# A change to a kernel

A Trainium2 kernel in raw Bass for eight cores. Each change is traced through the code before it is run; then its result is given, and at the end why.

## The inputs

From the reference program:

~~~python
kernel_name = 'mk_vit_tower_d2_tok_img768_r4_a6e4ff'
~~~

The reference program's inputs, by name, type and shape, before any split over the cores:

~~~text
x: float32 [32, 3, 96, 96]
L0_tok_W: float32 [192, 3, 16, 16]
L0_tok_b: float32 [192]
L0_attn_w_qkv: float32 [192, 576]
L0_attn_tab_vk: float32 [30, 16]
L0_attn_tab_hk: float32 [30, 16]
L0_attn_tab_vv: float32 [30, 16]
L0_attn_tab_hv: float32 [30, 16]
L0_attn_w_proj: float32 [192, 192]
L0_attn_b_proj: float32 [192]
L0_ffn_P: float32 [8, 192, 16]
L0_ffn_C: float32 [8, 64, 16]
L0_ffn_W1: float32 [8, 64, 16, 32]
L0_ffn_b1: float32 [8, 64, 32]
L0_ffn_W2: float32 [8, 64, 32, 16]
L0_ffn_b2: float32 [8, 64, 16]
L0_ffn_G1: float32 [128, 64]
L0_ffn_g1b: float32 [64]
L0_ffn_G2: float32 [64, 192]
L0_ffn_g2b: float32 [192]
L1_attn_norm_scale: float32 [192]
L1_attn_norm_bias: float32 [192]
L1_attn_W_attn: float32 [192, 576]
L1_attn_b_attn: float32 [576]
L1_attn_W_proj: float32 [192, 192]
L1_attn_b_proj: float32 [192]
L1_attn_sinks: float32 [12]
L1_attn_rezero: float32 [1]
L1_ffn_w_in: float32 [1024, 192]
L1_ffn_g_in: float32 [192]
L1_ffn_w_out: float32 [192, 512]
L1_ffn_g_out: float32 [512]
~~~

## The kernel

This version passes the check below. Parts that the changes do not touch are left out, as marked.

~~~python
import concourse.bass as bass
from concourse import mybir
from contextlib import ExitStack
F32, BF16 = mybir.dt.float32, mybir.dt.bfloat16
ACT, ALU, AX = mybir.ActivationFunctionType, mybir.AluOpType, mybir.AxisListType
CORES = 8
ALL_IMAGES, SIDE, PATCH = 32, 96, 16
IMAGES = ALL_IMAGES // CORES
GRID = SIDE // PATCH
TOK = GRID * GRID
NT = IMAGES * TOK
PER = 2
GROUPS = IMAGES // PER
GT = PER * TOK
E = 192
EC = E // 2
HEADS, HD = 12, 16
HP = 32
HG = HEADS // 4
QW = 64
NTW = (IMAGES - 1) * TOK + QW
PK = 3 * PATCH * PATCH // 128
ROWS, COLS = 7, 5
S_, R_, M_, H_, TOPK, G_ = 8, 16, 64, 32, 4, 64
CH = M_ * H_ // 128
UNITS = S_ * CH
HU = UNITS // 2
HELD = 96
W1_COLS = M_ * H_ + S_ * M_ * H_ // (S_ * R_)
EBLK = M_ // 32
FF = 512
LN_EPS, RMS_EPS, Q_EPS = 1e-5, 1e-6, 1e-5
NEG, TAKEN, SENTINEL = -1e30, -1e38, -3e38
ROUND = 1.5 * 2.0 ** 23
W_PARTS, Z_PARTS = (0, 1, 0, 1, 0, 2), (0, 0, 1, 1, 2, 0)
PRODUCTS = len(W_PARTS)
BIAS_ROW = R_ * PRODUCTS
STACK = BIAS_ROW + 3
MAIN, QUAD = 128, 32
LEFT = NT - MAIN
HALVES = 2
HH = S_ // HALVES
VH = HH + 1
W1_CHUNKS = 4
W_CHUNKS, W_CHUNK, W_FROM, W_AT = 4, 512, 8, 11
def spread(ap, axis, n):
    ap = ap.unsqueeze(axis)
    shape = list(ap.shape)
    shape[axis] = n
    return ap.to_broadcast(shape)
def group(p):
    return slice(p * GT, (p + 1) * GT)
def images(ap):
    return ap.rearrange("p (b t) -> p b t", t=TOK)
def out_quadrant(j):
    return 2 * (j % 2) + j // 2
def position_classes(ap):
    v = images(ap)
    grid = v[:, :, 1:TOK].rearrange("p b (r c) -> p b r c", c=COLS)
    return ([grid[:, :, r, :] for r in range(ROWS)] + [grid[:, :, :, c] for c in range(COLS)] + [v[:, :, 0:1]])
CLASSES = ROWS + COLS + 1
KEY_SLOTS = ROWS + 1
class LayerNorm:
    def __init__(self, nc, tag, sem, sb, ps, banks, ident, eps, src, xnT, scale=None, bias=None):
        self.eps = eps
        self.nc, self.ps, self.banks, self.ident, self.src, self.xnT = nc, ps, banks, ident, src, xnT
        self.scale, self.bias = scale, bias
        self.stats, self.mean_var = sb(f"{tag}_stats", [GT, GROUPS, 6]), sb(f"{tag}_mean_var", [GT, GROUPS, 2])
        self.rstd, self.xn = sb(f"{tag}_rstd", [GT, GROUPS]), sb(f"{tag}_xn", [GT, GROUPS, E])
        self.steps, self.rooted, self.inverted, self.normed = (sem(f"{tag}_{n}") for n in
                                                               ("steps", "rooted", "inverted", "normed"))
        self.turned, self.copied = sem(f"{tag}_turned"), sem(f"{tag}_copied")
    def token_stats(self, dve, ready, p):
        dve.wait_ge(ready, p + 1)
        self.nc.vector.bn_stats(self.stats[:, p, :], self.src[:, p, :]).then_inc(self.steps, 1)
    def token_mean_var(self, dve, p):
        dve.wait_ge(self.steps, 2 * p + 1)
        self.nc.vector.bn_aggr(self.mean_var[:, p, :], self.stats[:, p, :]).then_inc(self.steps, 1)
    def normalise(self, dve, p):
        dve.wait_ge(self.rooted, p + 1)
        self.nc.vector.reciprocal(self.rstd[:, p:p + 1], self.rstd[:, p:p + 1]).then_inc(self.inverted, 1)
        dve.wait_ge(self.inverted, p + 1)
        self.nc.vector.tensor_scalar(self.xn[:, p, :], self.src[:, p, :], self.mean_var[:, p, 0:1],
                                     self.rstd[:, p:p + 1], ALU.subtract, ALU.mult).then_inc(self.normed, 1)
    def vector(self, dve, ready, make):
        make(0)
        self.token_stats(dve, ready, 0)
        make(1)
        self.token_mean_var(dve, 0)
        dve.wait_ge(self.steps, 2)
        self.token_stats(dve, ready, 1)
        self.token_mean_var(dve, 1)
        for p in range(GROUPS):
            self.normalise(dve, p)
    def vector_one_by_one(self, dve, ready, make):
        for p in range(GROUPS):
            make(p)
            self.token_stats(dve, ready, p)
            self.token_mean_var(dve, p)
        for p in range(GROUPS):
            self.normalise(dve, p)
    def scalar_roots(self, act):
        for p in range(GROUPS):
            act.wait_ge(self.steps, 2 * p + 2)
            self.nc.scalar.activation(self.rstd[:, p:p + 1], self.mean_var[:, p, 1:2], ACT.Sqrt,
                                      bias=self.eps).then_inc(self.rooted, 1)
    def tensor(self, pe, p):
        pe.wait_ge(self.normed, p + 1)
        for a in range(2):
            last = self.nc.tensor.transpose(self.ps[0:EC, self.banks[p], a * GT:(a + 1) * GT],
                                            self.xn[:, p, a * EC:(a + 1) * EC], self.ident[0:GT, 0:GT])
        last.then_inc(self.turned, 1)
    def turned_rows(self, p):
        return self.ps[0:EC, self.banks[p], 0:2 * GT].rearrange("e (a t) -> e a t", a=2)
    def scalar(self, act, p):
        act.wait_ge(self.turned, p + 1)
        turned = self.turned_rows(p)
        if self.scale is None:
            self.nc.scalar.copy(self.xnT[0:EC, :, group(p)], turned).then_inc(self.copied, 1)
        else:
            for a in range(2):
                last = self.nc.scalar.activation(self.xnT[0:EC, a, group(p)], turned[:, a, :], ACT.Identity,
                                                 scale=self.scale[:, a:a + 1], bias=self.bias[:, a:a + 1])
            last.then_inc(self.copied, 1)
    def vector_out(self, dve, p):
        dve.wait_ge(self.turned, p + 1)
        for a in range(2):
            last = self.nc.vector.tensor_scalar(self.xnT[0:EC, a, group(p)], self.turned_rows(p)[:, a, :],
                                                self.scale[:, a:a + 1], self.bias[:, a:a + 1], ALU.mult, ALU.add)
        last.then_inc(self.copied, 1)
    def await_tokens(self, eng):
        eng.wait_ge(self.copied, GROUPS)
class Attention:
    GROUP_COLS = 128
    TURNED = ((4, 5), (7, 6))
    SUMS = ((0, 1), (2, 3))
    def __init__(self, nc, tag, sem, sb, ps, ident, QT, KT, va, UT, start, rows, sinks=None):
        self.nc, self.ps, self.ident, self.QT, self.KT, self.va, self.UT = nc, ps, ident, QT, KT, va, UT
        self.start, self.sinks = start, sinks
        self.keys = TOK if sinks is None else TOK + 1
        self.per = 1 if sinks is None else 2
        self.probs = [sb(f"{tag}_probs{p}", [128, HEADS * QW]) for p in range(GROUPS)]
        self.pt = [sb(f"{tag}_probs_by_key{p}", [128, HEADS // 2, 128]) for p in range(GROUPS)]
        self.top, self.den = sb(f"{tag}_row_max", [128, GROUPS, HEADS]), sb(f"{tag}_row_sum", [128, GROUPS, HEADS])
        self.inverse = sb(f"{tag}_sums_inverse", [128, GROUPS, HEADS])
        self.share, self.share_ready = sb(f"{tag}_share", [128, GROUPS, HG, 4, rows]), sem(f"{tag}_share")
        self.spread_done = sem(f"{tag}_shares_spread")
        self.cleared, self.scored, self.shifted = sem(f"{tag}_cleared"), sem(f"{tag}_scored"), sem(f"{tag}_shifted")
        self.steps, self.exp_ready = sem(f"{tag}_softmax_steps"), sem(f"{tag}_exp")
        self.turned, self.summed = sem(f"{tag}_turned"), sem(f"{tag}_summed")
        self.turned_copied = [sem(f"{tag}_turned_copied{p}") for p in range(GROUPS)]
        self.sums_copied = [sem(f"{tag}_sums_copied{p}") for p in range(GROUPS)] if sinks is None else None
        self.n = 0
    def gpsimd(self, pool):
        for p in range(GROUPS):
            self.nc.gpsimd.memset(self.probs[p][:, :].rearrange("q (h x) -> q h x", x=QW)[:, :, self.keys:QW],
                                  0.0).then_inc(self.cleared, 1)
        if self.sinks is not None:
            self.nc.gpsimd.memset(self.share[:, :, :, :, HD:], 0.0).then_inc(self.cleared, 1)
    def scores(self, pe, p):
        cols = p * self.GROUP_COLS
        if self.start is not None:
            for j in range(4):
                self.nc.tensor.matmul(self.ps[:, j, cols:cols + HG * TOK], self.start[0], self.start[1], start=True,
                                      stop=False, skip_group_check=True)
        for g in range(HG):
            for bb in range(PER):
                at = g * NT + (p * PER + bb) * TOK
                for j in range(4):
                    last = self.nc.tensor.matmul(
                        self.ps[QW * bb:QW * bb + TOK, j, cols + g * TOK:cols + (g + 1) * TOK],
                        self.QT[HP * j:HP * (j + 1), at:at + TOK], self.KT[HP * j:HP * (j + 1), at:at + TOK],
                        start=self.start is None, stop=True, skip_group_check=True)
        last.then_inc(self.scored, 1)
    def turn(self, pe, p):
        pe.wait_ge(self.cleared, GROUPS)
        pe.wait_ge(self.exp_ready, p + 1)
        for n in range(HEADS // 2):
            pair = self.probs[p][:, n * 128:(n + 1) * 128]
            out = self.ps[:, self.TURNED[p][n // 4], n % 4 * 128:(n % 4 + 1) * 128]
            last = self.nc.tensor.transpose(out, pair, self.ident[:, :])
            if n == 3:
                last.then_inc(self.turned, 1)
        last.then_inc(self.turned, 1)
    def weighted_sums(self, pe, p):
        pe.wait_ge(self.shifted, self.per * GROUPS)
        pe.wait_ge(self.turned_copied[p], 2)
        for g in range(HG):
            for bb in range(PER):
                for j in range(4):
                    row, jj, quad = QW * (j % 2), j // 2, HP * out_quadrant(j)
                    at = g * GT + bb * TOK
                    out = self.ps[quad:quad + HP, self.SUMS[p][j % 2], at:at + TOK]
                    last = self.nc.tensor.matmul(out, self.va[row:row + TOK, p * PER + bb, 2 * g + jj, :],
                                                 self.pt[p][row:row + TOK, 2 * g + jj, QW * bb:QW * bb + TOK],
                                                 start=True, stop=True)
        last.then_inc(self.summed, 1)
    def spread_shares(self, pe, p, out):
        pe.wait_ge(self.share_ready, p + 1)
        queries = self.ident[:, :].rearrange("q (b x) -> q b x", x=QW)[:, :, 0:TOK]
        for g in range(HG):
            last = self.nc.tensor.matmul(images(out(g)), self.share[:, p, g, :, :].rearrange("q j d -> q (j d)"), queries,
                                         start=True, stop=True)
        last.then_inc(self.spread_done, 1)
    def by_head(self, ap):
        return ap.rearrange("q (j g) -> q j g", j=4)
    def scores_of(self, p):
        cols = p * self.GROUP_COLS
        return self.ps[:, 0:4, cols:cols + HG * TOK].rearrange("q j (g k) -> q j g k", g=HG)
    def probs_of(self, p):
        return self.probs[p][:, :].rearrange("q (g j x) -> q j g x", j=4, g=HG)
    def shift(self, dve, p):
        nc, top = self.nc, self.top[:, p, :]
        dve.wait_ge(self.scored, GROUPS)
        nc.vector.reduce_max(self.by_head(top), self.scores_of(p), AX.X).then_inc(self.steps, 1)
        self.n += 1
        dve.wait_ge(self.steps, self.n)
        if self.sinks is not None:
            nc.vector.tensor_tensor(top, top, self.sinks[:, :], ALU.max).then_inc(self.steps, 1)
            self.n += 1
            dve.wait_ge(self.steps, self.n)
        nc.vector.tensor_tensor(self.probs_of(p)[:, :, :, 0:TOK], self.scores_of(p), spread(self.by_head(top), 3, TOK),
                                ALU.subtract).then_inc(self.shifted, 1)
        if self.sinks is not None:
            nc.vector.tensor_tensor(self.probs_of(p)[:, :, :, TOK], self.by_head(self.sinks), self.by_head(top),
                                    ALU.subtract).then_inc(self.shifted, 1)
    def scalar_exp(self, act, p):
        act.wait_ge(self.shifted, self.per * (p + 1))
        part = self.probs[p][:, :].rearrange("q (h x) -> q h x", x=QW)[:, :, 0:self.keys]
        self.nc.scalar.activation(part, part, ACT.Exp).then_inc(self.exp_ready, 1)
    def sum_up(self, dve, p):
        dve.wait_ge(self.exp_ready, p + 1)
        self.nc.vector.reduce_sum(self.by_head(self.den[:, p, :]), self.probs_of(p)[:, :, :, 0:self.keys], AX.X).then_inc(
            self.steps, 1)
        self.n += 1
        dve.wait_ge(self.steps, self.n)
        self.nc.vector.reciprocal(self.inverse[:, p, :].rearrange("q (g odd jj) -> q g jj odd", g=HG, odd=2),
                                  self.den[:, p, :].rearrange("q (jj odd g) -> q g jj odd", g=HG, odd=2)).then_inc(
            self.steps, 1)
        self.n += 1
        dve.wait_ge(self.steps, self.n)
        if self.sinks is not None:
            dve.wait_ge(self.cleared, GROUPS + 1)
        self.nc.vector.tensor_copy(self.share[:, p, :, :, 0:HD].rearrange("q g j d -> q (g j) d"),
                                   spread(self.inverse[:, p, :], 2, HD)).then_inc(self.share_ready, 1)
    def copy_turned(self, eng, copy, p, half):
        eng.wait_ge(self.turned, 2 * p + half + 1)
        first, last = 4 * half, (4, HEADS // 2)[half]
        copy(self.pt[p][:, first:last, :].rearrange("k n q -> k (n q)"),
             self.ps[:, self.TURNED[p][half], 0:(last - first) * 128]).then_inc(self.turned_copied[p], 1)
    def copy_sums(self, eng, copy, p, half):
        eng.wait_ge(self.summed, p + 1)
        rows = slice(64 * half, 64 * (half + 1))
        copy(self.UT[rows, :, group(p)], self.ps[rows, self.SUMS[p][half], 0:HG * GT].rearrange(
            "f (g q) -> f g q", g=HG)).then_inc(self.sums_copied[p], 1)
    def await_sums(self, eng, p):
        eng.wait_ge(self.sums_copied[p], 2)
def free_size(shape):
    n = 1
    for k in shape[1:]:
        n *= k
    return n
PACKS = {
# ... lines 264 to 276 left out
X_LOADS = [(0, 1), (1, 2), (2, 4), (4, PK)]
EARLY_PACKS = ("w1", "qkv0", "places0", "keys0", "sums0")
def program(nc, ins, shapes, ins_types, out):
    with ExitStack() as ctx:
        def sem(name):
            return ctx.enter_context(nc.semaphore(name))
        def allocator(stack):
            return lambda name, shape, dt=F32: stack.enter_context(nc.sbuf_tensor(name, shape, dt))
        sb, opening, closing = allocator(ctx), ExitStack(), ExitStack()
        early, late = allocator(opening), allocator(closing)
        ps = ctx.enter_context(nc.psum_tensor("banks", [128, 8, 512], F32))
        held, tiles, loaded = {}, {}, {}
# ... lines 289 to 307 left out
        def load(eng, pack):
            for tile, src in tiles[pack]:
                eng.dma_start(tile[:], src).then_inc(loaded[pack], 16)
        def await_pack(eng, pack):
            eng.wait_ge(loaded[pack], 16 * len(tiles[pack]))
# ... lines 313 to 315 left out
        ident = held["ident"]
# ... lines 317 to 321 left out
        w_sums, all_ones = sb("w_sums", [128, 2, W_CHUNKS]), sb("all_ones", [128, 128])
# ... lines 323 to 337 left out
        WT = S_ // 2
# ... lines 339 to 367 left out
        base_ready, k0_ready, v0_ready = sem("q0_scaled"), sem("k0_ready"), sem("v0_ready")
# ... lines 369 to 375 left out
        attn0 = Attention(nc, "a0", sem, early, ps, ident, QT0, KT0, va0, UT0, None, HD)
        opening.close()
        ctx.enter_context(closing)
        W = M_ + TOPK
# ... lines 380 to 383 left out
        w_rest = late("weight_rest", [128, HALVES, VH * M_])
        w_parts = late("weight_parts", [128, HALVES, VH * EBLK, 3, 32], BF16)
        xnT2 = late("xnT2_and_ones", [EC + 1, 2, NTW])
        QT1, KT1 = late("QT1", [128, HG * NT]), late("KT1", [128, HG * NT])
        k1_roped = late("k1_roped_parts", [128, HG * NT])
        va1 = late("va1", [128, IMAGES, HEADS // 2, HP])
        norm2 = LayerNorm(nc, "ln2", sem, late, ps, (3, 4), ident, held["eps"][0:GT, 0:1], h2, xnT2[:, :, 0:NT], held["norm_scale"],
                          held["norm_bias"])
        attn1 = Attention(nc, "a1", sem, late, ps, ident, QT1, KT1, va1, None,
                          (held["identb"][:, :], held["mask1"][:, :]), HP, held["sinks"])
        hiding = ExitStack()
        hidden = allocator(hiding)("hidden", [128, HELD * NT])
        q1_done, k1_done, v1_done = sem("q1_product"), sem("k1_product"), sem("v1_product")
        q1_ready, k1_parts, k1_folded, k1_ready, v1_ready = (sem("q1_ready"), sem("k1_parts"), sem("k1_folded"),
                                                             sem("k1_ready"), sem("v1_ready"))
        out1_done = sem("out1_product")
        hiding.close()
        OT1, share1 = late("OT1", [128, HG, NT]), late("share1", [128, GROUPS, HG * GT])
        share1_ready, o1_ready = sem("share1_ready"), sem("o1_ready")
# ... lines 403 to 422 left out
        def head_columns(bank, rows=128):
            return ps[0:rows, bank, 0:HG * NT]
        def q_of_group(ap, p):
            return ap.rearrange("f (g b t) -> f g b t", g=HG, t=TOK)[:, :, PER * p:PER * (p + 1), :]
        def unit(u):
            half, rest = divmod(u, HU)
            row, rest = divmod(rest, EBLK * HH)
            blk, j = divmod(rest, HH)
            return half, j, row + 8 * blk, row
        def triple(t):
            return range(3 * t, min(3 * t + 3, UNITS))
        TRIPLES = -(-UNITS // 3)
        def sextet(i):
            return range(6 * i, min(6 * i + 6, UNITS))
        SEXTETS = -(-UNITS // 6)
        def at_unit(u):
            return u % HELD * NT
        def triples_of(i):
            return (sextet(i)[-1]) // 3 + 1
        def turned_parts(bank):
            return ps[0:96, bank, :].bitcast(BF16)[:, 0:VH * MAIN].rearrange("m (j t) -> m j t", t=MAIN)
        def turned_weights(bank):
            return ps[:, bank, VH * MAIN // 2:VH * MAIN // 2 + NT]
        WEIGHT_CHUNKS = [(k, c) for k, n in enumerate((2 * 2 * FF, 4 * E)) for c in range(-(-n // W_CHUNK))]
        def weight_totals():
            return ps[:, pair_of_sextet(W_AT), 512 - 2 * W_CHUNKS:512]
        def stay_warm(n, bank):
            for _ in range(n):
                nc.tensor.matmul(ps[:, bank, :], zeros[:, 0:128], zeros[:, :], start=True, stop=True)
        HALF = HH * M_
        SBANK = (6, 7)
        PAIR = (3, 5)
        ROUTE1 = 4
        def pair_of_half(h):
            return PAIR[(0, 1 + ROUTE1)[h] % 2]
        def pair_of_sextet(i):
            return PAIR[(1 + i if i < ROUTE1 else 2 + i) % 2]
        def by_block(ap):
            return ap.rearrange("t (n m) -> t n m", m=32)
        def weights_flat(h):
            return by_block(ex[:, h, :, :].rearrange("t s m -> t (s m)"))
        def cut_weights(eng, ops, h):
            parts, left = w_parts[:, h, :, :, :], by_block(w_rest[:, h, :])
            eng.wait_ge(weighed, h + 1)
            ops.tensor_copy(parts[:, :, 0, :], weights_flat(h)).then_inc(w_cut[h], 1)
            eng.wait_ge(w_cut[h], 1)
            ops.tensor_tensor(left, weights_flat(h), parts[:, :, 0, :], ALU.subtract).then_inc(w_cut[h], 1)
            eng.wait_ge(w_cut[h], 2)
            ops.tensor_copy(parts[:, :, 1, :], left).then_inc(w_cut[h], 1)
            eng.wait_ge(w_cut[h], 3)
            ops.tensor_tensor(parts[:, :, 2, :], left, parts[:, :, 1, :], ALU.subtract).then_inc(w_cut[h], 1)
        def copy_parts(copy, h, blk):
            own = g_stack[:, HH * (EBLK * h + blk):HH * (EBLK * h + blk + 1), :]
            parts = turned_parts(pair_of_half(h) + blk)
            copy(own[:, :, 0:MAIN], parts[:, 0:HH, :]).then_inc(g_copied[h], 1)
            copy(own[:, :, MAIN:NT], parts[:, HH, :].rearrange("m (j t) -> m j t", t=QUAD)[:, :, 0:LEFT]).then_inc(
                g_copied[h], 1)
        def preload(function, column):
            nc.scalar.activation(act_junk[0:1, column:column + 1], zeros[0:1, 0:1], function)
        VBANK = 6
        def bank_bf16(rows, bank, width):
            return ps[0:rows, bank, :].bitcast(BF16)[:, 0:width]
        def load_x(eng, k):
            lo, hi = X_LOADS[k]
            eng.dma_start(emb[:, lo:hi, :], ins["emb"][:, lo:hi, :]).then_inc(emb_loaded[k], 16)
        with nc.Block() as block:
# ... lines 489 to 495 left out
                def part_stacked(n):
                    sp.wait_ge(w1_cut, (1, 3, 4)[n])
                    for k, part in enumerate(W_PARTS):
                        if part == n:
                            sp.dma_start(w_stack[k:BIAS_ROW:PRODUCTS, :, :],
                                         w1_parts[n][:, 0:M_ * H_]).then_inc(w1_stacked, 16)
                    sp.dma_start(w_stack[BIAS_ROW + n:BIAS_ROW + n + 1, :, :],
                                 w1_parts[n][:, M_ * H_:W1_COLS]).then_inc(w1_stacked, 16)
# ... lines 504 to 515 left out
            def _(pe):
# ... lines 517 to 532 left out
                stay_warm(4, 7)
                pe.wait_ge(norm0.steps, 4)
                stay_warm(4, 7)
                await_pack(pe, "first")
# ... lines 537 to 551 left out
                def values(xnT, step, w, done):
                    for b in range(IMAGES):
                        for odd in range(2):
                            for a in range(2):
                                last = nc.tensor.matmul(
                                    ps[QW * odd:QW * (odd + 1), VBANK, b * EC:(b + 1) * EC], xnT[:, a, b * step:b * step + QW],
                                    w[:, a, odd * EC:(odd + 1) * EC], start=a == 0, stop=a == 1)
                    last.then_inc(done, 1)
                def by_classes(matrices, src, bank, done):
                    out = head_columns(bank, matrices.shape[2])
                    for n, (cols, to) in enumerate(zip(position_classes(src), position_classes(out))):
                        last = nc.tensor.matmul(to, matrices[:, n, :], cols, start=n == 0, stop=n == CLASSES - 1,
                                                skip_group_check=True)
                    last.then_inc(done, 1)
# ... lines 566 to 575 left out
                            if i == len(sides[side]) - 1:
                                last.then_inc((q0_classed, q0_by_column)[side], 1)
                stay_warm(3, 2)
                pe.wait_ge(k0_ready, 1)
                pe.wait_ge(q0_ready, 1)
                attn0.scores(pe, 0)
                pe.wait_ge(q0_ready, 2)
                attn0.scores(pe, 1)
                values(xnT0, TOK, held["wv0"], v0_done)
                pe.wait_ge(attn0.shifted, 1)
                stay_warm(2, 7)
                attn0.turn(pe, 0)
                stay_warm(2, 7)
                pe.wait_ge(v0_ready, 1)
                attn0.turn(pe, 1)
                for p in range(GROUPS):
                    attn0.weighted_sums(pe, p)
                    stay_warm(2, (4, 7)[p])
                for p in range(GROUPS):
                    attn0.spread_shares(pe, p, lambda g: ps[0:4 * HD, 4, g * NT + p * GT:g * NT + (p + 1) * GT])
                await_pack(pe, "sums0")
                for p in range(GROUPS):
                    attn0.await_sums(pe, p)
                by_classes(held["value_classes"], UT0[:, :, :].rearrange("p g t -> p (g t)"), 0, o0_classed)
                def project_out(p, w, src, done):
                    for g in range(HG):
                        last = nc.tensor.matmul(ps[0:GT, 1 + p, 0:E], src[:, g, group(p)], w[:, g, :], start=g == 0,
                                                stop=g == HG - 1)
                    last.then_inc(done, 1)
# ... lines 605 to 644 left out
                            last = nc.tensor.transpose(to[:, j, :], parts, held["identb"][:, :])
# ... lines 646 to 663 left out
                def first(t):
                    if t == 2:
                        pe.wait_ge(z_copied, 2)
                    if t >= 3:
                        pe.wait_ge(gelu_done, t - 2)
                    for u in triple(t):
                        half, j, c, _ = unit(u)
                        s = HH * half + j
                        last = nc.tensor.matmul(ps[:, t % 3, (u % 3) * NT:(u % 3 + 1) * NT],
                                                w_stack[:, s, c * 128:(c + 1) * 128], z_stack[:, s, :], start=True,
                                                stop=True)
                    last.then_inc(h_done, 1)
                def spread_weights(i):
# ... lines 677 to 682 left out
                    if i >= 2 and i != ROUTE1 + 1:
                        pe.wait_ge(mult_done, i - 1 if i < ROUTE1 else i if i == ROUTE1 else i - 1)
                    if i == W_AT:
                        pe.wait_ge(w_measured, len(WEIGHT_CHUNKS))
# ... lines 687 to 750 left out
                for p in range(GROUPS):
                    nc.tensor.matmul(ps[0:GT, 1 + p, 0:E], gated[:, group(p)], held["G2"][:, :], start=True,
                                     stop=True).then_inc(g2_done, 1)
                stay_warm(11, 7)
                for p in range(GROUPS):
# ... lines 756 to 759 left out
                for bank, w, done in ((5, "wk1", k1_done), (6, "wq1", q1_done)):
                    for g in range(HG):
                        for a in range(2):
                            last = nc.tensor.matmul(ps[:, bank, g * NT:(g + 1) * NT], held[w][:, a, g, :],
                                                    xnT2[:, a, 0:NT], start=a == 0, stop=a == 1)
                    last.then_inc(done, 1)
                pe.wait_ge(k1_parts, 1)
                nc.tensor.matmul(head_columns(4), held["fold"][:, :], k1_roped[:, :], start=True, stop=True).then_inc(
                    k1_folded, 1)
                stay_warm(3, 7)
                pe.wait_ge(q1_ready, 1)
                pe.wait_ge(k1_ready, 1)
                attn1.scores(pe, 0)
                attn1.scores(pe, 1)
                values(xnT2, TOK, held["wv1"], v1_done)
                pe.wait_ge(attn1.shifted, 1)
                stay_warm(3, 7)
                attn1.turn(pe, 0)
                stay_warm(2, 7)
# ... lines 779 to 820 left out
            def _(act):
# ... lines 822 to 830 left out
                act.wait_ge(q0_done, 1)
                nc.scalar.mul(base[:, :], head_columns(4), HD ** -0.5).then_inc(base_ready, 1)
                act.wait_ge(q0_by_column, 1)
                for p in range(GROUPS):
                    nc.scalar.copy(q_of_group(QT0[:, :], p), q_of_group(head_columns(7), p)).then_inc(q0_halved, 1)
                def copy_values(va, done, ready):
                    act.wait_ge(done, 1)
                    nc.scalar.copy(va[:, :, :, 0:HD], ps[:, VBANK, 0:IMAGES * EC].rearrange(
                        "k (b h d) -> k b h d", b=IMAGES, d=HD)).then_inc(ready, 1)
                attn0.scalar_exp(act, 0)
                act.wait_ge(va0_started, 1)
                copy_values(va0, v0_done, v0_ready)
                attn0.scalar_exp(act, 1)
                attn0.copy_turned(act, nc.scalar.copy, 0, 1)
                attn0.copy_turned(act, nc.scalar.copy, 1, 1)
                attn0.copy_sums(act, nc.scalar.copy, 0, 0)
                attn0.copy_sums(act, nc.scalar.copy, 0, 1)
                attn0.copy_sums(act, nc.scalar.copy, 1, 0)
                act.wait_ge(attn0.spread_done, GROUPS)
                nc.scalar.copy(share0[:, :, :].rearrange("f g t -> f (g t)"), head_columns(4)[0:4 * HD, :]).then_inc(
                    share0_ready, 1)
                preload(ACT.Sqrt, 7)
# ... lines 853 to 860 left out
                def copy_z(half):
                    act.wait_ge(z_stacked, half + 1)
                    banks = slice(2 * half, 2 * half + 2)
                    nc.scalar.copy(z_stack[0:BIAS_ROW, :, :].rearrange("k (q s) t -> k q (s t)", s=2)[:, banks, :],
                                   ps[0:BIAS_ROW, banks, 0:2 * NT]).then_inc(z_copied, 1)
# ... lines 866 to 910 left out
                for p in range(GROUPS):
                    act.wait_ge(attn1.spread_done, p + 1)
                    nc.scalar.copy(share1[:, p, :], ps[:, 4 + p, 0:HG * GT]).then_inc(share1_ready, 1)
                preload(ACT.Sqrt, 4)
# ... lines 915 to 919 left out
                def copy_x(p):
                    act.wait_ge(x_turned, p + 1)
                    nc.scalar.copy(xqT[p][:, :], bank_bf16(EC, 2 + p, 2 * GT)).then_inc(x_copied, 1)
                def silu(p):
                    act.wait_ge(up_done, 2 * p + 1)
                    act.wait_ge(units_ready, 1)
                    nc.scalar.activation(sil[:, p, :], ps[0:GT, 5 + 2 * p, :], ACT.Silu,
                                         scale=f_dq[:, p:p + 1]).then_inc(silu_ready, 1)
                def squares(p):
                    act.wait_ge(y_ready, p + 1)
                    nc.scalar.activation(sil[:, p, :], y[:, p, :], ACT.Square, accum_out=y_ss[:, p:p + 1]).then_inc(
                        y_squared, 1)
# ... lines 932 to 945 left out
            def _(dve):
# ... lines 947 to 950 left out
                def embedded(p):
                    dve.wait_ge(tok_done, p + 1)
                    nc.vector.tensor_tensor(h0[:, p, :], ps[0:GT, p, 0:E], held["tok_b"][:, :], ALU.add).then_inc(
                        h0_ready, 1)
# ... lines 955 to 957 left out
                nc.vector.tensor_tensor(images(KT0[:, :]), images(head_columns(5)),
                                        spread(held["kconst"][:, :], 1, HG * IMAGES), ALU.add).then_inc(k0_ready, 1)
                dve.wait_ge(q0_classed, 1)
                for p in range(GROUPS):
# ... lines 962 to 977 left out
                def attended(p):
                    dve.wait_ge(out0_done, p + 1)
                    nc.vector.tensor_tensor(h1[:, p, :], ps[0:GT, 1 + p, 0:E], hb0[:, p, :], ALU.add).then_inc(h1_ready, 1)
# ... lines 981 to 988 left out
                dve.wait_ge(z_cut, 1)
                nc.vector.tensor_tensor(z_rest[:, :], zT[:, 0:NT], z_parts[0][:, :], ALU.subtract).then_inc(z_cut, 1)
                dve.wait_ge(z_cut, 2)
                nc.vector.tensor_copy(z_parts[1][:, :], z_rest[:, :]).then_inc(z_cut, 1)
                dve.wait_ge(z_cut, 3)
                nc.vector.tensor_tensor(z_parts[2][:, :], z_rest[:, :], z_parts[1][:, :], ALU.subtract).then_inc(z_cut, 1)
                def find_best(h):
                    dve.wait_ge(e_copied, h + 1)
                    for s in range(VH):
                        last = nc.vector.max(best[:, h, s, :], sc[:, h, s, 0:M_])
                    last.then_inc(best_ready, 1)
                def centre_best(h):
                    dve.wait_ge(best_ready, h + 1)
                    nc.vector.tensor_tensor(best_exp[:, h, :, :], best[:, h, :, 0:TOPK],
                                            spread(best[:, h, :, 0], 2, TOPK), ALU.subtract).then_inc(best_centred, 1)
                    nc.vector.tensor_copy(wanted[:, h, :, 0:TOPK], best[:, h, :, 0:TOPK]).then_inc(wanted_ready, 1)
                def mark(h):
                    dve.wait_ge(wanted_ready, h + 1)
                    for s in range(VH):
                        last = nc.vector.match_replace(marked[:, h, s, :], wanted[:, h, s, :], sc[:, h, s, :], 2 * TAKEN)
                    last.then_inc(marked_ready, 1)
                def shares(h):
                    dve.wait_ge(best_exp_ready, h + 1)
                    nc.vector.reduce_sum(total[:, h, :], best_exp[:, h, :, :], AX.X).then_inc(share_steps, 1)
                    dve.wait_ge(share_steps, 2 * h + 1)
                    nc.vector.reciprocal(total[:, h, :], total[:, h, :]).then_inc(share_steps, 1)
                def weigh(h):
                    dve.wait_ge(e_shared, h + 1)
                    dve.wait_ge(marked_ready, h + 1)
                    nc.vector.scalar_tensor_tensor(ex[:, h, :, :], marked[:, h, :, 0:M_], TAKEN, ex[:, h, :, :],
                                                   ALU.is_lt, ALU.mult).then_inc(weighed, 1)
                def copy_weights(h):
                    dve.wait_ge(g_turned, h + 1)
                    bank = pair_of_half(h)
                    for blk in range(EBLK if h else 1):
                        copy_parts(nc.vector.tensor_copy, h, blk)
                    for q in range(HH // 2):
                        if q == 1 and h == 0:
                            dve.wait_ge(g_copied[h], 2 * EBLK)
                        last = nc.vector.tensor_copy(wt[:, 2 * h + q, :], turned_weights(bank + q))
                    last.then_inc(wt_copied, 1)
# ... lines 1030 to 1041 left out
                for i in range(SEXTETS):
# ... lines 1043 to 1051 left out
                    if i == W_AT + 1:
                        dve.wait_ge(w_scaled, 1)
                        for k, size in enumerate((E * 2 * FF, E * FF)):
                            nc.vector.tensor_scalar(w_step[:, k:k + 1], w_total[:, k:k + 1], 1.0 / size, Q_EPS, ALU.mult,
                                                    ALU.max).then_inc(w_scaled, 1)
                    if i == W_AT + 2:
                        dve.wait_ge(w_scaled, 3)
                        nc.vector.reciprocal(w_inv[:, :], w_step[:, :]).then_inc(w_scaled, 1)
                        nc.vector.tensor_scalar(w_unit[:, :], w_step[:, :], 1.0 / 127.0, None, ALU.mult).then_inc(w_scaled, 1)
                    own = hidden[:, at_unit(6 * i):at_unit(6 * i) + len(units) * NT].rearrange("p (b n) -> p b n", b=wide[0])
                    nc.vector.tensor_tensor(own, own, ps[:, pair_of_sextet(i):pair_of_sextet(i) + wide[0], 0:wide[1]],
# ... lines 1063 to 1067 left out
                def expert_layer_added(p):
                    dve.wait_ge(g2_done, p + 1)
                    nc.vector.tensor_tensor(h2[:, p, :], ps[0:GT, 1 + p, 0:E], hb1[:, p, :], ALU.add).then_inc(
                        h2_ready, 1)
# ... lines 1072 to 1076 left out
                nc.vector.tensor_tensor(images(k1_roped[:, :]), images(head_columns(5)),
                                        spread(held["rope_k"][:, :], 1, HG * IMAGES), ALU.mult).then_inc(k1_parts, 1)
                dve.wait_ge(q1_done, 1)
                nc.vector.tensor_tensor(images(QT1[:, :]), images(head_columns(6)),
                                        spread(held["rope_q"][:, :], 1, HG * IMAGES), ALU.mult).then_inc(q1_ready, 1)
                def attended_again(p):
                    dve.wait_ge(biases_added, 3)
                    dve.wait_ge(out1_done, p + 1)
                    nc.vector.scalar_tensor_tensor(h3[:, p, :], ps[0:GT, 1 + p, 0:E], held["rezero"][0:GT, :], hb2[:, p, :],
                                                   ALU.mult, ALU.add).then_inc(h3_ready, 1)
                    dve.wait_ge(h3_ready, p + 1)
                    nc.vector.bn_stats(f_stats[:, p, :], h3[:, p, :]).then_inc(f_measured, 1)
                def gained(p):
                    dve.wait_ge(f_measured, 2 * p + 1)
                    nc.vector.bn_aggr(f_mv[:, p, :], f_stats[:, p, :]).then_inc(f_measured, 1)
                    dve.wait_ge(f_measured, 2 * p + 2)
                    nc.vector.scalar_tensor_tensor(xg[:, p, :], h3[:, p, :], f_mv[:, p, 0:1], held["gb_in"][0:GT, :],
                                                   ALU.subtract, ALU.mult).then_inc(x_gained, 1)
                    dve.wait_ge(x_gained, p + 1)
                    nc.vector.tensor_reduce(f_amax[:, p:p + 1], xg[:, p, :], AX.X, ALU.max,
                                            apply_absolute_value=True).then_inc(x_steps, 1)
                def shared_out(p):
                    dve.wait_ge(attn1.summed, p + 1)
                    dve.wait_ge(share1_ready, p + 1)
                    for half in range(2):
                        rows = slice(64 * half, 64 * (half + 1))
                        nc.vector.tensor_tensor(OT1[rows, :, group(p)], ps[rows, attn1.SUMS[p][half], 0:HG * GT].rearrange(
                            "f (g q) -> f g q", g=HG), share1[rows, p, :].rearrange("f (g q) -> f g q", g=HG),
                                                ALU.mult).then_inc(o1_ready, 1)
# ... lines 1106 to 1116 left out
                def greatest(root, amax, inverse, steps, n):
                    nc.vector.scalar_tensor_tensor(amax[:, :], root[:, :], Q_EPS, amax[:, :], ALU.mult,
                                                   ALU.max).then_inc(steps, 1)
                    dve.wait_ge(steps, n + 1)
                    nc.vector.reciprocal(inverse[:, :], amax[:, :]).then_inc(steps, 1)
                    nc.vector.reciprocal(root[:, :], root[:, :]).then_inc(steps, 1)
                    dve.wait_ge(steps, n + 2)
                    return n + 3
                def quantise(p, src, inverse, dst, steps, n, done):
                    nc.vector.tensor_scalar(src[:, p, :], src[:, p, :], inverse[:, p:p + 1], 127.0, ALU.mult,
                                            ALU.mult).then_inc(steps, 1)
                    dve.wait_ge(steps, n + 1)
                    nc.vector.tensor_scalar(src[:, p, :], src[:, p, :], ROUND, ROUND + 127.0, ALU.add,
                                            ALU.min).then_inc(steps, 1)
                    dve.wait_ge(steps, n + 2)
                    nc.vector.tensor_scalar(dst[:, p, :], src[:, p, :], ROUND - 128.0, ROUND, ALU.max,
                                            ALU.subtract).then_inc(done, 1)
                    return n + 2
                def value_of_step(root, amax, w, dq, steps, n):
                    dve.wait_ge(steps, n)
                    nc.vector.scalar_tensor_tensor(dq[:, :], amax[:, :], w_unit[0:GT, w:w + 1], root[:, :], ALU.mult,
                                                   ALU.mult).then_inc(units_ready, 1)
# ... lines 1139 to 1145 left out
                def gate(p):
                    dve.wait_ge(units_ready, 1)
                    dve.wait_ge(silu_ready, p + 1)
                    dve.wait_ge(up_done, 2 * p + 2)
                    nc.vector.scalar_tensor_tensor(y[:, p, :], ps[0:GT, 4 + 2 * p, :], f_dq[:, p:p + 1], sil[:, p, :],
                                                   ALU.mult, ALU.mult).then_inc(y_ready, 1)
                def greatest_gained(p):
                    nc.vector.tensor_reduce(y_amax[:, p:p + 1], yg[:, p, :], AX.X, ALU.max,
                                            apply_absolute_value=True).then_inc(y_steps, 1)
                gate(0)
                gate(1)
# ... lines 1157 to 1174 left out
            def _(pool):
                nc.gpsimd.memset(xnT0[:, :, NT:NTW], 0.0).then_inc(pads0, 1)
                attn0.gpsimd(pool)
                nc.gpsimd.memset(w_sums[:, :, :], 0.0).then_inc(sums_cleared, 1)
                nc.gpsimd.memset(all_ones[:, :], 1.0).then_inc(sums_cleared, 1)
                def add_bias(dst, src, ready, bias):
                    pool.wait_ge(ready, GROUPS)
                    nc.gpsimd.tensor_tensor(dst[:, :, :], src[:, :, :], spread(bias, 1, GROUPS), ALU.add).then_inc(
                        biases_added, 1)
                nc.gpsimd.memset(zT[:, NT:MAIN + QUAD], 0.0).then_inc(z_padded, 1)
# ... lines 1185 to 1191 left out
                nc.gpsimd.tensor_copy(va0[:, :, :, :].rearrange("k b h d -> k (b h) d"),
                                      spread(held["v_start0"], 1, IMAGES * HEADS // 2)).then_inc(va0_started, 1)
                pool.wait_ge(w1_cut, 1)
                for cols in quarters:
# ... lines 1196 to 1207 left out
                def centre(h):
                    pool.wait_ge(e_copied, h + 1)
                    pool.wait_ge(best_ready, h + 1)
                    nc.gpsimd.tensor_tensor(ex[:, h, :, :], sc[:, h, :, 0:M_], spread(best[:, h, :, 0], 2, M_),
                                            ALU.subtract).then_inc(e_centred, 1)
                def share_out(h):
                    pool.wait_ge(e_exp, h + 1)
                    pool.wait_ge(share_steps, 2 * h + 2)
                    nc.gpsimd.tensor_tensor(ex[:, h, :, :], ex[:, h, :, :], spread(total[:, h, :], 2, M_),
                                            ALU.mult).then_inc(e_shared, 1)
# ... lines 1218 to 1230 left out
                for k, w in enumerate((held["w_in"], held["w_out"])):
                    nc.gpsimd.tensor_scalar(w, w, w_inv[0:w.shape[0], k:k + 1], ROUND, ALU.mult, ALU.add).then_inc(
                        w_rounded, 1)
                    pool.wait_ge(w_rounded, 3 * k + 1)
                    nc.gpsimd.tensor_scalar(w, w, ROUND + 1.0, ROUND - 1.0, ALU.min, ALU.max).then_inc(w_rounded, 1)
                    pool.wait_ge(w_rounded, 3 * k + 2)
                    nc.gpsimd.tensor_scalar(w_q[k][:], w, ROUND, None, ALU.subtract).then_inc(w_rounded, 1)
                pool.wait_ge(scaled_bias_ready, 1)
                add_bias(hb2, h2, h2_ready, scaled_bias[:, :])
                pool.wait_ge(y_ready, 1)
                nc.gpsimd.tensor_tensor(yg[:, 0, :], y[:, 0, :], held["gb_out"][0:GT, :], ALU.mult).then_inc(y0_gained, 1)
def laid_out(x, x_own, np, bf16):
# ... lines 1243 to 1249 left out
    def by_token(v):
        return np.broadcast_to(v, (GT, v.shape[-1]))
# ... lines 1252 to 1254 left out
    def rows(w):
        return w.reshape(2, EC, -1).transpose(1, 0, 2)
    def by_head(w):
        p = z(w.shape[0], HEADS, HP)
        p[:, :, :w.shape[1] // HEADS] = w.reshape(w.shape[0], HEADS, -1)
        return rows(p.reshape(w.shape[0], -1)).reshape(EC, 2, HG, 128)
    def even_then_odd(w):
        return w.reshape(w.shape[0], HG, 2, 2, HD).transpose(0, 3, 1, 2, 4).reshape(w.shape[0], E)
    def by_head_rows(w):
        p = z(HG, 4, HP, E)
        for j in range(4):
            p[:, out_quadrant(j), :HD] = w.reshape(HG, 4, HD, E)[:, j]
        return p.transpose(1, 2, 0, 3).reshape(128, HG, E)
# ... lines 1268 to 1279 left out
        def fill(n, tab, count, base, k):
            idx = [0 if k == count or j == count else min(max(j - k, -MAXREL), MAXREL) + MAXREL + 1
                   for j in range(count + 1)]
            for h in range(4):
                if value_side:
                    m[n, h, base:base + count + 1, h, :HD] = tab[idx]
                else:
                    m[n, h, :HD, h, base:base + count + 1] = tab[idx].T
# ... lines 1288 to 1298 left out
    keys, halves = classes(a["L0_attn_tab_vk"], a["L0_attn_tab_hk"], False), z(2, 64, KEY_SLOTS, 4, HP)
# ... lines 1300 to 1313 left out
    C = z(S_, R_, S_, M_)
# ... lines 1315 to 1340 left out
    def with_bias(chunks, bias):
        p = z(EC + 1, *chunks.shape[1:])
        p[:EC] = chunks
        p[EC, 0] = bias
        return p
    def rotary(w, bias):
        def pairs(v):
            v = v.reshape(v.shape[0], HEADS, HD)
            return np.concatenate([v, v[:, :, other]], axis=2).reshape(v.shape[0], -1)
        return with_bias(by_head(pairs(w)), pairs(bias[None, :]).reshape(HG, 128))
# ... lines 1351 to 1353 left out
    rope = z(4, 2, HD, TOK)
    freqs = (1.0 / np.float32(10000.0) ** (np.arange(0, HD, 2, dtype=f) / np.float32(HD))).astype(f)
    ang = np.outer(np.arange(TOK, dtype=f), freqs).astype(f)
    for d in range(HD):
        rope[:, 0, d, :] = np.cos(ang[:, d // 2])
        rope[:, 1, d, :] = np.sin(ang[:, d // 2]) * f(1 if d % 2 else -1)
    out["rope_k"] = rope.reshape(128, TOK)
    out["rope_q"] = (rope * f(HD ** -0.5)).reshape(128, TOK)
    out["fold"] = np.kron(np.eye(4, dtype=f), np.kron(np.ones((2, 2), f), np.eye(HD, dtype=f)))
    m1 = z(2, QW, HG, TOK)
    m1[:, :TOK] = np.where(np.arange(TOK)[None, :] <= np.arange(TOK)[:, None], 0, NEG)[:, None, :]
    out["mask1"] = m1.reshape(128, -1).astype(bf16)
    out["sinks"] = np.broadcast_to(a["L1_attn_sinks"].reshape(HG, 4).T.reshape(1, HEADS), (128, HEADS))
    out["norm_scale"] = a["L1_attn_norm_scale"].reshape(2, EC).T
    out["norm_bias"] = a["L1_attn_norm_bias"].reshape(2, EC).T
    out["rezero"] = np.broadcast_to(a["L1_attn_rezero"].reshape(1, 1), (128, 1))
    out["gb_in"] = np.broadcast_to(a["L1_ffn_g_in"], (128, E))
    out["gb_out"] = np.broadcast_to(a["L1_ffn_g_out"], (128, FF))
    out["w_in"] = rows(a["L1_ffn_w_in"].T)
    out["w_out"] = a["L1_ffn_w_out"].T.reshape(4, 128, E).transpose(1, 0, 2)
    return out
def packed(arrays, np):
    out = {}
    for pack, names in PACKS.items():
# ... lines 1378 to 1389 left out
def kernel(**inputs):
# ... lines 1391 to 1398 left out
    for core in range(CORES):
# ... lines 1400 to 1404 left out
    for name, a in packed(views, _np).items():
        args[name] = nc.dram_tensor(f"in_{name}_dram", a.shape, _mybir.dt.from_np(a.dtype), kind="ExternalInput").ap()
    out = nc.dram_tensor("out_0_dram", (NT, E), F32, kind="ExternalOutput").ap()
# ... lines 1408 to 1411 left out
~~~

## The check

Each version is built for the chip and then run in the instruction-level simulator with its race detector on. The run must end, and the outputs must be finite and agree with the reference within bounds. A version can fail by a data race, a semaphore race, a deadlock, NaN or inf, wrong values, a read of memory that it has not written, or a refusal by the build. The simulator fills memory that was never written with NaN and refuses most reads of bytes that still belong to an earlier tile.

## Change 1, to the kernel above

~~~diff
--- before.py
+++ after.py
@@ -138,7 +138,6 @@
         self.nc, self.ps, self.ident, self.QT, self.KT, self.va, self.UT = nc, ps, ident, QT, KT, va, UT
         self.start, self.sinks = start, sinks
         self.keys = TOK if sinks is None else TOK + 1
-        self.per = 1 if sinks is None else 2
         self.probs = [sb(f"{tag}_probs{p}", [128, HEADS * QW]) for p in range(GROUPS)]
         self.pt = [sb(f"{tag}_probs_by_key{p}", [128, HEADS // 2, 128]) for p in range(GROUPS)]
         self.top, self.den = sb(f"{tag}_row_max", [128, GROUPS, HEADS]), sb(f"{tag}_row_sum", [128, GROUPS, HEADS])
@@ -157,18 +156,22 @@
                                   0.0).then_inc(self.cleared, 1)
         if self.sinks is not None:
             self.nc.gpsimd.memset(self.share[:, :, :, :, HD:], 0.0).then_inc(self.cleared, 1)
+    def start_scores(self, pe):
+        ident, mask, ones = self.start
+        for p in range(GROUPS):
+            for j in range(4):
+                to = self.scores_of(p)[:, j, :, :]
+                self.nc.tensor.matmul(to, ident, mask, start=True, stop=False, skip_group_check=True)
+                self.nc.tensor.matmul(to[:, :, TOK], ones, self.sinks[0:1, j * HG:(j + 1) * HG], start=False, stop=False,
+                                      skip_group_check=True)
     def scores(self, pe, p):
         cols = p * self.GROUP_COLS
-        if self.start is not None:
-            for j in range(4):
-                self.nc.tensor.matmul(self.ps[:, j, cols:cols + HG * TOK], self.start[0], self.start[1], start=True,
-                                      stop=False, skip_group_check=True)
         for g in range(HG):
             for bb in range(PER):
                 at = g * NT + (p * PER + bb) * TOK
                 for j in range(4):
                     last = self.nc.tensor.matmul(
-                        self.ps[QW * bb:QW * bb + TOK, j, cols + g * TOK:cols + (g + 1) * TOK],
+                        self.ps[QW * bb:QW * bb + TOK, j, cols + g * self.keys:cols + g * self.keys + TOK],
                         self.QT[HP * j:HP * (j + 1), at:at + TOK], self.KT[HP * j:HP * (j + 1), at:at + TOK],
                         start=self.start is None, stop=True, skip_group_check=True)
         last.then_inc(self.scored, 1)
@@ -183,7 +186,7 @@
                 last.then_inc(self.turned, 1)
         last.then_inc(self.turned, 1)
     def weighted_sums(self, pe, p):
-        pe.wait_ge(self.shifted, self.per * GROUPS)
+        pe.wait_ge(self.shifted, GROUPS)
         pe.wait_ge(self.turned_copied[p], 2)
         for g in range(HG):
             for bb in range(PER):
@@ -206,7 +209,7 @@
         return ap.rearrange("q (j g) -> q j g", j=4)
     def scores_of(self, p):
         cols = p * self.GROUP_COLS
-        return self.ps[:, 0:4, cols:cols + HG * TOK].rearrange("q j (g k) -> q j g k", g=HG)
+        return self.ps[:, 0:4, cols:cols + HG * self.keys].rearrange("q j (g k) -> q j g k", g=HG)
     def probs_of(self, p):
         return self.probs[p][:, :].rearrange("q (g j x) -> q j g x", j=4, g=HG)
     def shift(self, dve, p):
@@ -215,17 +218,10 @@
         nc.vector.reduce_max(self.by_head(top), self.scores_of(p), AX.X).then_inc(self.steps, 1)
         self.n += 1
         dve.wait_ge(self.steps, self.n)
-        if self.sinks is not None:
-            nc.vector.tensor_tensor(top, top, self.sinks[:, :], ALU.max).then_inc(self.steps, 1)
-            self.n += 1
-            dve.wait_ge(self.steps, self.n)
-        nc.vector.tensor_tensor(self.probs_of(p)[:, :, :, 0:TOK], self.scores_of(p), spread(self.by_head(top), 3, TOK),
-                                ALU.subtract).then_inc(self.shifted, 1)
-        if self.sinks is not None:
-            nc.vector.tensor_tensor(self.probs_of(p)[:, :, :, TOK], self.by_head(self.sinks), self.by_head(top),
-                                    ALU.subtract).then_inc(self.shifted, 1)
+        nc.vector.tensor_tensor(self.probs_of(p)[:, :, :, 0:self.keys], self.scores_of(p),
+                                spread(self.by_head(top), 3, self.keys), ALU.subtract).then_inc(self.shifted, 1)
     def scalar_exp(self, act, p):
-        act.wait_ge(self.shifted, self.per * (p + 1))
+        act.wait_ge(self.shifted, p + 1)
         part = self.probs[p][:, :].rearrange("q (h x) -> q h x", x=QW)[:, :, 0:self.keys]
         self.nc.scalar.activation(part, part, ACT.Exp).then_inc(self.exp_ready, 1)
     def sum_up(self, dve, p):
@@ -390,7 +386,7 @@
         norm2 = LayerNorm(nc, "ln2", sem, late, ps, (3, 4), ident, held["eps"][0:GT, 0:1], h2, xnT2[:, :, 0:NT], held["norm_scale"],
                           held["norm_bias"])
         attn1 = Attention(nc, "a1", sem, late, ps, ident, QT1, KT1, va1, None,
-                          (held["identb"][:, :], held["mask1"][:, :]), HP, held["sinks"])
+                          (held["identb"][:, :], held["mask1"][:, :], all_ones[0:1, :]), HP, held["sinks"])
         hiding = ExitStack()
         hidden = allocator(hiding)("hidden", [128, HELD * NT])
         q1_done, k1_done, v1_done = sem("q1_product"), sem("k1_product"), sem("v1_product")
@@ -582,12 +578,13 @@
                 pe.wait_ge(q0_ready, 2)
                 attn0.scores(pe, 1)
                 values(xnT0, TOK, held["wv0"], v0_done)
+                stay_warm(3, 7)
                 pe.wait_ge(attn0.shifted, 1)
-                stay_warm(2, 7)
+                stay_warm(3, 7)
                 attn0.turn(pe, 0)
-                stay_warm(2, 7)
+                attn0.turn(pe, 1)
+                stay_warm(2, 1)
                 pe.wait_ge(v0_ready, 1)
-                attn0.turn(pe, 1)
                 for p in range(GROUPS):
                     attn0.weighted_sums(pe, p)
                     stay_warm(2, (4, 7)[p])
@@ -766,7 +763,8 @@
                 pe.wait_ge(k1_parts, 1)
                 nc.tensor.matmul(head_columns(4), held["fold"][:, :], k1_roped[:, :], start=True, stop=True).then_inc(
                     k1_folded, 1)
-                stay_warm(3, 7)
+                attn1.start_scores(pe)
+                stay_warm(1, 7)
                 pe.wait_ge(q1_ready, 1)
                 pe.wait_ge(k1_ready, 1)
                 attn1.scores(pe, 0)
@@ -838,9 +836,9 @@
                     nc.scalar.copy(va[:, :, :, 0:HD], ps[:, VBANK, 0:IMAGES * EC].rearrange(
                         "k (b h d) -> k b h d", b=IMAGES, d=HD)).then_inc(ready, 1)
                 attn0.scalar_exp(act, 0)
+                attn0.scalar_exp(act, 1)
                 act.wait_ge(va0_started, 1)
                 copy_values(va0, v0_done, v0_ready)
-                attn0.scalar_exp(act, 1)
                 attn0.copy_turned(act, nc.scalar.copy, 0, 1)
                 attn0.copy_turned(act, nc.scalar.copy, 1, 1)
                 attn0.copy_sums(act, nc.scalar.copy, 0, 0)
@@ -1360,8 +1358,8 @@
     out["rope_k"] = rope.reshape(128, TOK)
     out["rope_q"] = (rope * f(HD ** -0.5)).reshape(128, TOK)
     out["fold"] = np.kron(np.eye(4, dtype=f), np.kron(np.ones((2, 2), f), np.eye(HD, dtype=f)))
-    m1 = z(2, QW, HG, TOK)
-    m1[:, :TOK] = np.where(np.arange(TOK)[None, :] <= np.arange(TOK)[:, None], 0, NEG)[:, None, :]
+    m1 = z(2, QW, HG, TOK + 1)
+    m1[:, :TOK, :, :TOK] = np.where(np.arange(TOK)[None, :] <= np.arange(TOK)[:, None], 0, NEG)[:, None, :]
     out["mask1"] = m1.reshape(128, -1).astype(bf16)
     out["sinks"] = np.broadcast_to(a["L1_attn_sinks"].reshape(HG, 4).T.reshape(1, HEADS), (128, HEADS))
     out["norm_scale"] = a["L1_attn_norm_scale"].reshape(2, EC).T
~~~

### Trace

1. The diff, hunk by hunk.
   - `self.per` is removed from `Attention.__init__`.
   - `start_scores` is new: PSUM banks 0 to 3, both groups, with `start=True` mask matmuls and `start=False` sink matmuls. `scores` loses its mask matmuls and uses a key pitch of `self.keys`.
   - `weighted_sums` waits for `shifted >= GROUPS`.
   - `scores_of` covers `HG * self.keys` columns.
   - `shift` drops the two sink instructions; one subtract covers `self.keys` columns. `scalar_exp` waits for `p + 1`.
   - `attn1.start` gains `all_ones[0:1, :]`.
   - PE, layer 0: warm counts change, and `attn0.turn(pe, 1)` moves ahead of `pe.wait_ge(v0_ready, 1)`, with `stay_warm(2, 1)` between them.
   - PE, layer 1: `attn1.start_scores(pe)` follows the fold.
   - ACT: `attn0.scalar_exp(act, 1)` moves ahead of `copy_values(va0, v0_done, v0_ready)`.
   - Host: `mask1` becomes [128, 3*37].
   - Left out: classes, hold, kernel, laid_out, packed, second, spread_weights, turn_weights (some in part); no step rests on their unseen lines.

2. Shapes. TOK = 36, so `keys` is 36 for attn0 and 37 for attn1. HG*37 = 111, inside `GROUP_COLS = 128`; group 1 takes columns 128..238. The score matmul for g = 2 writes columns cols+74..cols+109, leaving cols+110 for the sink. The mask is (2, 64, 3, 37), reshaped to [128, 111]; its assignment broadcasts (36,1,36) into (2,36,3,36) and leaves column 36 at zero. Element counts match the output [128, 3, 37].

3. Sink values. Does the slice select the right heads? The host lays out `reshape(HG, 4).T.reshape(1, HEADS)`, which is j-major, so `[j*HG:(j+1)*HG]` holds g = 0..2 of row j. `ones` is [1,128] and the moving operand [1,3], both fp32 in SBUF; the output is [128,3] fp32 in PSUM. Order and operand memories are legal.

4. Counts of `shifted`. Each `shift` now increments it once, so two groups reach 2. `weighted_sums` asks for 2, and `scalar_exp` asks for 1 and then 2. For attn0, `per` was already 1. The pool memset still begins at `self.keys` = 37, disjoint from the subtract's 0:37. Closed by the counts.

5. New PE reads in layer 1. `all_ones` is written by a pool memset with `sums_cleared`; `held["sinks"]` comes from a pack formerly read by DVE. Which pack holds it, and whether PE awaits that pack, lies in left-out lines. This stays open and is not counted.

6. Banks 0 to 3 at `start_scores`. DVE reads banks 1 and 2 in `expert_layer_added`, which precedes the normalisation that `norm2.tensor` needs; bank 3 is a norm2 bank, drained with `copied`. The q1 and k1 products read `xnT2`; the wait ahead of them is in left-out lines. No printed line shows a conflict.

7. Layer 0, moved `turn(1)`. Which banks does it write? `TURNED = ((4, 5), (7, 6))`, and `out = self.ps[:, self.TURNED[p][n // 4], n % 4 * 128:(n % 4 + 1) * 128]`. For p = 1: n = 0..3 write bank 7, columns 0..511; n = 4 writes bank 6, columns 0..127; n = 5 writes bank 6, columns 128..255.
   Who else holds bank 6? `VBANK = 6`, and `values(xnT0, TOK, held["wv0"], v0_done)` writes `IMAGES * EC` = 384 columns of it, rows 0..127. ACT reads all 384 in `copy_values`, from `ps[:, VBANK, 0:IMAGES * EC]`, and then increments `v0_ready`.

8. Does a line still order that read before the new write? Before the change, `pe.wait_ge(v0_ready, 1)` stood directly ahead of `attn0.turn(pe, 1)`. Now PE runs turn(0), turn(1), `stay_warm(2, 1)`, and only then waits for `v0_ready`. The waits inside turn(1) are `cleared >= 2` and `exp_ready >= 2`.
   `exp_ready` reaches 2 when ACT's `scalar_exp(act, 1)` completes. On ACT, `copy_values` now comes after that exp: it waits for `va0_started >= 1` and `v0_done >= 1`, then reads bank 6. So PE's release comes from an instruction ahead of the copy, and nothing after the copy gates PE. Had the copy kept its old place before exp(1), ACT's strict FIFO would have offered some order; the ACT hunk removes even that.

9. Timing. After `exp_ready` = 2, PE issues four transposes into bank 7 and then two into bank 6, while ACT starts a 384-column copy of bank 6. The sets overlap in columns 0..255 on all partitions. The Trainium skill's PSUM page says two engines on one bank and quadrant at once collide, and that semaphores should guard by bank and quadrant. Even without simultaneity no semaphore orders the read before the overwrite, so `va0` may receive transposed probabilities. This finding holds on every schedule.

10. Other layer 0 moves. `stay_warm(2, 1)` writes bank 1 after turn(1) was released by exp(1), which needed `shifted` = 2, so DVE has finished reading the scores there. Bank 7 warm matmuls precede turn(1) on PE, and TensorE matmuls complete in order. There is no cycle: ACT's copy needs only `v0_done`, issued before the turns, and `va0_started`.

11. Layer 1 accumulation. Per bank j the order is: p = 0 mask with `start=True`, p = 0 sink, later p = 1 mask with `start=True` in the same bank, then `scores(0)` with `start=False`. The PSUM page states that `first_mm` clears the written bits of the whole 2 KiB bank over the written quadrants. The p = 1 mask therefore clears group 0's bits at columns 0..110, and `scores(0)` overwrites the mask instead of adding. The passing `by_classes` depends on that same bank-wide clear, since only n = 0 starts. Formerly each mask was followed at once by its own scores. Group 0 thus loses its causal mask: finite wrong values in images 0 and 1.

12. Ranking. Two faults stand. The bank 6 overlap comes in layer 0, is unordered on every schedule and is what a race detector looks for; the lost mask comes later and shows only in the compared output. The forecast is a data race between PE's `attn0.turn(pe, 1)` and ACT's `copy_values` on bank 6, with wrong values behind it.

Verdict before the run: it fails with a data race (chance of passing: 3 in 100).

### Result

The version failed with a data race.

~~~text
PsumBankConflict: PSUM bank conflict (core 0): PE WRITE(banks) and the earlier Activation READ(banks) both use PSUM bank 6, partitions 0-31, and nothing orders them: the earlier instruction is Activation instruction #14 and engine PE is only synchronized with Activation instructions through #13.
Prior Instruction I-1225 : ACT TensorCopy wait:S[v0_product]>=1 out=[dt.float32@va0_set:[[768, 128], [32, 24], [1, 16]]] in=[dt.float32@banks_set+3072:[[4096, 128], [1, 384]]]  update:S[v0_ready]++1
Current Instruction I-269 :  PE Matmult out=[dt.float32@banks_set+3072:[[4096, 128], [1, 128]]] in=[dt.float32@pack_first_f_set+192:[[323, 128], [1, 128]], dt.float32@a0_probs1_set+512:[[768, 128], [1, 128]]] start_tensor_calc=True stop_tensor_calc=True is_transpose=True tile_size=(128, 128) tile_position=(0, 0) 
~~~

## Trying a fix

Steps 7 to 9 found this fault: PE I-269 is the n = 4 transpose of `attn0.turn(pe, 1)`, and ACT I-1225 is the 384-column bank 6 copy, ACT #14, while PE is synchronised only through #13. The `v0_ready` wait must precede that turn. Step 11's bank-wide clear needs `start=True` on group 0's mask only.

~~~diff
--- before.py
+++ after.py
@@ -162,5 +162,5 @@
             for j in range(4):
                 to = self.scores_of(p)[:, j, :, :]
-                self.nc.tensor.matmul(to, ident, mask, start=True, stop=False, skip_group_check=True)
+                self.nc.tensor.matmul(to, ident, mask, start=p == 0, stop=False, skip_group_check=True)
                 self.nc.tensor.matmul(to[:, :, TOK], ones, self.sinks[0:1, j * HG:(j + 1) * HG], start=False, stop=False,
                                       skip_group_check=True)
@@ -583,7 +583,7 @@
                 stay_warm(3, 7)
                 attn0.turn(pe, 0)
+                pe.wait_ge(v0_ready, 1)
                 attn0.turn(pe, 1)
                 stay_warm(2, 1)
-                pe.wait_ge(v0_ready, 1)
                 for p in range(GROUPS):
                     attn0.weighted_sums(pe, p)
~~~

The moved wait orders the whole bank 6 copy before the transposes, and the copy needs only `v0_done` and `va0_started`, so no cycle forms. Group 1's mask then finds clear bits in columns 128..238 and overwrites, while group 0 keeps its set bits for the score sums. The main risk is step 5: whether PE awaits the pack of `sinks` and the memset of `all_ones` rests on left-out lines. Most likely both are ordered. Chance of passing: 77 in 100.

The patched version passed the check.

The run confirms that the patched version passes; it was not run on a chip. The moved wait cures the bank 6 fault. It gives up the overlap of `turn(1)` with the value copy, also for the four transposes into bank 7. The `start=p == 0` edit was never tested alone. "The copy needs only `v0_done` and `va0_started`" is false: ACT's in-order queue also puts it behind `scalar_exp(act, 1)`, which waits for `shifted` >= 2; still no cycle. That `sinks` and `all_ones` are ordered was a guess at left-out lines.

## Why change 1 failed

The rule is the PSUM page's: guard PSUM by bank and quadrant, whatever the columns. A wait on a compute instruction's increment covers, of its engine's own compute work, only that instruction and those ahead of it in the in-order queue. Before the change the wait on `v0_ready`, raised by the copy itself, stood ahead of `turn(1)`. After it, the last ACT count that `turn(1)` waited for was `exp_ready`, raised by an exp that stands ahead of the copy. A chip would be harmed if the accesses meet: the page measures a collision error and wrong read data, and a late copy would read overwritten values.

The trace in hindsight. The forecast was right, and steps 7 and 8 decided it.

Step 9's "This finding holds on every schedule" is about the missing order; whether the two accesses meet depends on timing.

Step 10's "ACT's copy needs only `v0_done`" leaves out that the copy also stands behind both exps on ACT, so `shifted` has to reach 2 first. The scores that this needs are issued before the turns, so there is still no cycle.

Step 11's second fault was never run by itself: the first run stopped in layer 0, and the patched version mends both. Its rule follows from the bank-wide clear, with the start flag kept on the first mask of each bank. The pass shows no fault where steps 5 and 6 rested on left-out lines, but it does not show which of those lines gives the order.

To carry over. When a wait is moved past an access to a shared PSUM bank, or another engine's work on that bank is reordered, list every other engine's access to the bank. For each that must come first, check that a remaining wait counts that access or something ordered after it, such as a later compute instruction on the same in-order queue.
